# A change to a kernel

A Trainium2 kernel in raw Bass. Each change is traced through the code before it is run; then its result is given, and at the end why.

## The inputs

From the reference program:

~~~python
kernel_name = 'mk_vit_tower_cls_d2_tok_img1024_r4_85040b'
~~~

The reference program's inputs, by name, type and shape:

~~~text
x: float32 [32, 3, 96, 96]
cls_tok: float32 [1, 1, 256]
L0_tok_cls_token: float32 [1, 1, 256]
L0_tok_cls_pos_embedding: float32 [1, 1, 256]
L0_tok_ln1_g: float32 [768]
L0_tok_ln1_b: float32 [768]
L0_tok_W: float32 [768, 256]
L0_tok_bias: float32 [256]
L0_tok_ln2_g: float32 [256]
L0_tok_ln2_b: float32 [256]
L0_attn_w_attn: float32 [768, 256]
L0_attn_w_proj: float32 [256, 256]
L0_ffn_weight: float32 [256, 256]
L0_ffn_aux_weight1: float32 [256, 256]
L0_ffn_aux_weight2: float32 [256, 256]
L0_ffn_bias: float32 [256]
L1_attn_Wq: float32 [256, 256]
L1_attn_bq: float32 [256]
L1_attn_Wk: float32 [256, 256]
L1_attn_bk: float32 [256]
L1_attn_Wv: float32 [256, 256]
L1_attn_bv: float32 [256]
L1_attn_Wo: float32 [256, 256]
L1_attn_bo: float32 [256]
L1_attn_head_mask: float32 [16]
L1_ffn_Wg: float32 [256, 16]
L1_ffn_bg: float32 [16]
L1_ffn_W1: float32 [16, 256, 1024]
L1_ffn_b1: float32 [16, 1024]
L1_ffn_W2: float32 [16, 1024, 256]
L1_ffn_b2: float32 [16, 256]
~~~

## The kernel

This version passes the check below. Parts that the changes do not touch are left out, as marked.

~~~python
import functools
from contextlib import ExitStack
import numpy as np
import concourse.bass as bass
from concourse import mybir
F32 = mybir.dt.float32
BF16 = mybir.dt.bfloat16
U32 = mybir.dt.uint32
ALU = mybir.AluOpType
ACT = mybir.ActivationFunctionType
AX = mybir.AxisListType
NIMG, CH, IMG, PATCH, DIM = 32, 3, 96, 16, 256
HP = IMG // PATCH
SEQ = HP * HP + 2
NTOK = NIMG * SEQ
HEADS, HD = 16, 16
KC = DIM // 128
PC = CH * PATCH * PATCH // 128
TILE_IMGS = 3
TROWS = TILE_IMGS * SEQ
TILES = -(-NIMG // TILE_IMGS)
GROUP_IMGS = 6
GCOLS = GROUP_IMGS * SEQ
GROUPS = -(-NIMG // GROUP_IMGS)
PAIRS = NIMG // 2
PCOLS = 2 * SEQ
BROW = 64
PROWS = BROW + SEQ
HSTART = [0, 3, 6, 9, 12, 13]
VW = HD + 1
EXP, HID = 16, 1024
ROW = 2 * DIM + 2
HC = HID // 128
CAP = -(-NTOK // EXP)
ECOLS = 96
GROWS = 80
XBUF = 1280
XNB = 3
VIMGS = 12
XROWS = 128
XGROUPS = [(0, 1), (1, 2), (2, 4), (4, 7), (7, 11)]
XG = 3
SLOTS = 4
EPS = 1e-5
MAGIC = 12582912.0
NEG = -1.0e30
DROP = 65536.0
TAB = {"ident": 128, "head": 8, "quarter": 4, "block": HEADS, "upto": TROWS, "iota": EXP, "ids": TILES, "pos": DIM}
COLS = {"g1": PC, "be1": PC, "bq": KC, "bk": KC, "bv": KC, "gate": KC * EXP, "b1": EXP * HC}
LIVE_ROWS = ["L0_tok_bias", "L0_ffn_bias", "L1_attn_bo", "L1_ffn_bg", "L1_attn_head_mask"]
def constants():
# ... lines 52 to 58 left out
        at = 2 if h == HEADS - 1 else h % 3
# ... lines 60 to 72 left out
    pos = np.tile(one, (TILE_IMGS, 1)).astype(np.float32)
    parts = {"ident": np.eye(128, dtype=np.float32), "head": head, "quarter": quarter, "block": block, "upto": upto, "iota": iota, "ids": ids, "pos": pos}
    tab = np.zeros((128, sum(TAB.values())), np.float32)
    at = 0
    for name, width in TAB.items():
# ... lines 78 to 83 left out
def score_order(w):
    f, r, i, d = np.meshgrid(np.arange(KC), np.arange(2), np.arange(4), np.arange(HD), indexing="ij")
    return w[..., ((8 * r + 4 * f + i) * HD + d).reshape(-1)]
def by_rows(w):
    return np.ascontiguousarray(w.reshape(-1, 128, w.shape[-1]).transpose(1, 0, 2).reshape(128, -1))
def laid_out(inputs):
# ... lines 90 to 98 left out
    gain, add, cls_pos = [np.zeros((XROWS, DIM), np.float32) for _ in range(3)]
    for a in range(TILE_IMGS):
        at = a * SEQ
# ... lines 102 to 108 left out
    return {
# ... lines 110 to 118 left out
        "in_w1": inputs["L1_ffn_W1"], "in_w2": inputs["L1_ffn_W2"], "in_b2": inputs["L1_ffn_b2"]}
def rows(t):
    return min(TROWS, NTOK - t * TROWS)
def cols(t):
    return slice(t * TROWS, t * TROWS + rows(t))
def gcols(g):
    return slice(g * GCOLS, min((g + 1) * GCOLS, NTOK))
def bc(ap, axis, n):
    v = ap.unsqueeze(axis)
    shape = list(v.shape)
    shape[axis] = n
    return v.to_broadcast(shape)
PAIR, TILE, LAYER, EAGER = 7.41, 13.26, 122.3, 311.95
GOAL = {"xs": -93.1, "cs": -310.0, "bs": -102.8, "asum": 15.0, "qs": -223.3, "fB": -96.3, "fW": 10.1, "wo": 45.6, "bo": -63.5,
# ... lines 133 to 135 left out
COST = {"pe": {"cs": 3.5, "bs": 2.6, "qs": 0.3, "fB": 1.75, "fW": 1.75, "bo": 0.9, "tok": 2.62, "lnt": 0.36, "qk": 3.12, "v": 0.88, "s0": 0.85, "s1": 0.62,
# ... lines 137 to 142 left out
HANDOVER = {"pe": 0.22, "dve": 0.1, "act": 0.12, "pool": 0.12, "sp": 3.0}
ARRIVES = {("pe", "cs"): 6.0, ("pe", "bs"): 6.0, ("dve", "asum"): 10.0, ("dve", "wo"): 25.0, ("pe", "fB"): 22.0}
XARRIVES = [8.5, 11.0, 15.0, 20.0, 26.0]
EMPTIES = {"cs": "dve", "bs": "dve", "qs": "dve", "fB": "act", "fW": "act", "bo": "dve", "tok": "dve", "lnt": "act", "ot": "act", "proj": "dve",
           "ffn": "dve", "log": "dve", "cnt": "dve", "v": "act", "qk": "act"}
STATS = ("xs", "tok", "lns")
def last_pair(t):
    return min((TILE_IMGS * t + TILE_IMGS - 1) // 2, PAIRS - 1)
def needs():
    after = {}
    def step(engine, kind, l, n, *before):
        after[(engine, kind, l, n)] = list(before)
    def pair(engine, kind, m):
        return [(engine, kind) + divmod(m, PAIRS)] if m >= 0 else []
# ... lines 157 to 200 left out
    for m in range(4 * SLOTS):
# ... lines 202 to 242 left out
    after = needs()
    engines = list(COST)
    orders = {e: [] for e in engines}
# ... lines 246 to 248 left out
    norms, stats, uses, xns = [], [], [], []
# ... lines 250 to 259 left out
        before = list(after[s])
# ... lines 261 to 267 left out
        at = max(free[e], ARRIVES.get((e, kind), 0.0))
# ... lines 269 to 279 left out
        at, s, name = min(chosen, key=lambda c: c[0])
# ... lines 281 to 297 left out
def order(engine):
    return plan()[engine]
def tower(nc, i, k, out):
    tasks = order("pe")
    uses = {}
# ... lines 303 to 323 left out
    xbuf = nc.dram_tensor("expert_in", [XBUF, ROW], F32, kind="Internal").ap()
    with ExitStack() as ctx:
        def sb(name, shape, dt=F32):
            return ctx.enter_context(nc.sbuf_tensor(name, shape, dt))
        def sem(name):
            return ctx.enter_context(nc.semaphore(name))
        def carve(arena, sizes):
            at, found = 0, []
            for s in sizes:
                found.append(arena[:, at:at + s])
                at += s
            return found
        early = sb("early", [128, 19584])
# ... lines 337 to 342 left out
        w1s = [s[:, 0:2048].rearrange("p (k n) -> p k n", k=KC) for s in slot]
        w2s = [s[:, 2048:4096].rearrange("p (c n) -> p c n", c=HC) for s in slot]
        mid = sb("mid", [128, 14312])
# ... lines 346 to 348 left out
        P = P_.rearrange("p (b h n) -> p b h n", b=2, h=HEADS)
# ... lines 350 to 356 left out
        xe_, xeT_, hT_, ysb_, b2B_ = carve(mid, [EXP * ROW, EXP * KC * ECOLS, 2 * HC * CAP, 2 * DIM, 2 * DIM])
        xe = xe_.rearrange("p (e n) -> p e n", e=EXP)
        xeT = xeT_.rearrange("p (e k n) -> p e k n", e=EXP, k=KC)
        hT = hT_.rearrange("p (b c n) -> p b c n", b=2, c=HC)
        ysb = ysb_.rearrange("p (b n) -> p b n", b=2)
        b2B = b2B_.rearrange("p (b n) -> p b n", b=2)
        tokens = sb("tokens", [TROWS, TILES, ROW])
# ... lines 364 to 371 left out
        attn0 = sb("attn0", [128, 4 * KC * DIM])
        attn1 = sb("attn1", [128, 4 * KC * DIM])
        qkvT, wqkvT = [w[:, 0:3 * KC * DIM].rearrange("p (k n) -> p k n", k=KC) for w in (attn0, attn1)]
        projT, woT = [w[:, 3 * KC * DIM:4 * KC * DIM].rearrange("p (k n) -> p k n", k=KC) for w in (attn0, attn1)]
        ffnW = sb("ffnW", [128, KC, DIM])
        cols_ = sb("cols", [128, sum(COLS.values())])
        g1, be1, bq, bk, bv, gateW_, b1T = carve(cols_, COLS.values())
        gateW = gateW_.rearrange("p (k n) -> p k n", k=KC)
        tab = sb("tab", [128, sum(TAB.values())])
        ident, headm, quarterm, blockm, upto, iota, ids, addA = carve(tab, TAB.values())
# ... lines 382 to 406 left out
        idf = sb("idf", [TROWS, TILES])
# ... lines 408 to 410 left out
        pos = sb("pos", [TROWS, 2])
        drop = sb("drop", [TROWS, 1])
        base = sb("base", [TROWS, 2])
        sloti = sb("sloti", [TROWS, TILES], U32)
        idx = sb("idx", [CAP, 2], U32)
        bank = [ctx.enter_context(nc.psum_tensor(f"bank{b}", [128, 1024], F32)) for b in range(4)]
# ... lines 417 to 419 left out
        G = [bank[3][:, 0:512], bank[3][:, 512:1024], bank[2][:, 0:512]]
        Hp = [bank[0][:, :].rearrange("p (f n) -> p f n", f=2), bank[1][:, :].rearrange("p (f n) -> p f n", f=2)]
        Yp = [G[2], Op]
# ... lines 423 to 430 left out
        km_ready, vb_ready = sem("km_ready"), sem("vb_ready")
        v_spread = [sem("v_spread0"), sem("v_spread1")]
        s_full, p_ready, p_exp, pt_full, pt_ready = sem("s_full"), sem("p_ready"), sem("p_exp"), sem("pt_full"), sem("pt_ready")
        o_full, on_ready = sem("o_full"), sem("on_ready")
        bo_added, tanh_ready, neg_ready, oh_ready, se_ready = (
            sem("bo_added"), sem("tanh_ready"), sem("neg_ready"), sem("oh_ready"), sem("se_ready"))
        slots_ready, scattered, pad_zero, ohs_ready = sem("slots_ready"), sem("scattered"), sem("pad_zero"), sem("ohs_ready")
        xe_loaded = [sem(f"xe_loaded{j}") for j in range(-(-EXP // XG))]
        xe_full, xe_free = [sem("xe_full0"), sem("xe_full1")], [sem("xe_free0"), sem("xe_free1")]
        w1_here, w2_here = [sem(f"w1_here{s}") for s in range(SLOTS)], [sem(f"w2_here{s}") for s in range(SLOTS)]
        w1_used = [sem(f"w1_used{s}") for s in range(SLOTS)]
        hid_full, hid_act, hid_dve = [[sem(f"{n}{b}") for b in range(2)] for n in ("hid_full", "hid_act", "hid_dve")]
        y_full, y_taken, r_ready, r_stored, b2_here = [[sem(f"{n}{b}") for b in range(2)] for n in ("y_full", "y_taken", "r_ready", "r_stored", "b2_here")]
        stored = sem("stored")
        dve_done, pool_done = sem("dve_done"), sem("pool_done")
        def chain(eng, s):
            count = [0]
            def link(ins):
                count[0] += 1
                ins.then_inc(s, 1)
                eng.wait_ge(s, count[0])
            return link
        def v_spread_count(u):
            return sum(16 * 3 * (rows(v % TILES) // SEQ) for v in range(u % 2, u + 1, 2))
        def v3(image, count):
            at = image % VIMGS
            half = v3a if at < 6 else v3b
            return half[:, at % 6:at % 6 + count, :]
        def g_use(n):
            return n % 3, n // 3
        def emptied(eng, n):
            b, g = g_use(n)
            eng.wait_ge(g_free[b], g + 1)
        def half_w1(queue, s, e, half):
            queue.dma_start(w1s[s][:, half, :], i["in_w1"][e, half * 128:(half + 1) * 128, :].rearrange("e p n -> p (e n)")).then_inc(w1_here[s], 16)
        def half_w2(queue, s, e, half):
            at = slice(half * HC // 2, (half + 1) * HC // 2)
            queue.dma_start(w2s[s][:, at, :], i["in_w2"][e, half * HID // 2:(half + 1) * HID // 2, :].rearrange("e (c p) n -> p (e c) n", p=128)).then_inc(w2_here[s], 16)
        first_loads = [(load, s, half) for s in range(SLOTS) for load in (half_w1, half_w2) for half in range(2)]
        out_rows = out.rearrange("b s n -> (b s) n")
        block = ctx.enter_context(nc.Block())
        @block.sync
        def _(sp):
            def by_feature(j):
                t0, t1 = XGROUPS[j]
                sp.dma_start(xT_[:, t0 * PC * TROWS:t1 * PC * TROWS], i["in_xf"][:, t0 * PC * TROWS:t1 * PC * TROWS]).then_inc(l_xf[j], 16)
            sp.dma_start(tokW.rearrange("p k n -> p (k n)"), i["in_tokw"]).then_inc(l_tokw, 16)
            by_feature(0)
            sp.dma_start(attn0[:, :], i["in_attn0"]).then_inc(l_attn0, 16)
            by_feature(1)
            by_feature(2)
            sp.dma_start(maskb[:, :], k["k_mask"]).then_inc(l_mask, 16)
            by_feature(3)
            by_feature(4)
            sp.dma_start(temp_[:, 0:3 * KC * DIM], i["in_ffn0"]).then_inc(l_ffn0, 16)
            sp.dma_start(attn1[:, :], i["in_attn1"]).then_inc(l_attn1, 16)
            sp.dma_start(xbuf.rearrange("(p r) n -> p (r n)", p=128), k["k_empty"]).then_inc(l_zero, 16)
            for kind, l, n in order("sp"):
                m = l * TILES + n + 1
                first = 2 * PAIRS * l + TILE_IMGS * n
                count = rows(n) // SEQ
                emptied(sp, uses[(kind, l, n)])
                if m == 3:
                    emptied(sp, uses[("fW", 0, 0)])
                if first + count > VIMGS:
                    sp.wait_ge(vb_ready, (first + count - 1 - VIMGS) // 2 + 1)
                for a in range(count):
                    for j in range(3):
                        sp.dma_start(v3(first + a, 1)[j * SEQ:(j + 1) * SEQ, 0, :], vt[a * SEQ:(a + 1) * SEQ, (m - 1) % 2, :]).then_inc(v_spread[(m - 1) % 2], 16)
            for t in range(TILES):
                emptied(sp, uses[("proj", 1, t)])
                sp.dma_start(out_rows[cols(t), :], h[0:rows(t), t, :]).then_inc(stored, 16)
            sp.wait_ge(scattered, 16 * TILES)
            for e in range(0, EXP, 2):
                sp.dma_start(xe[0:GROWS, e, :], xbuf[e * CAP:e * CAP + GROWS, :]).then_inc(xe_loaded[e // XG], 16)
            with sp.Fori(1, EXP // SLOTS) as it:
                for s in range(SLOTS):
                    sp.wait_ge(w1_used[s], it)
                    for half in range(2):
                        half_w1(sp, s, bass.ds(it * SLOTS + s, 1), half)
                    sp.wait_ge(y_full[s % 2], it * (SLOTS // 2) + s // 2 - 1)
                    for half in range(2):
                        half_w2(sp, s, bass.ds(it * SLOTS + s, 1), half)
        @block.gpsimd
        def _(pool):
# ... lines 516 to 529 left out
            for kind, l, n in order("pool"):
# ... lines 531 to 568 left out
                elif kind == "scat":
# ... lines 570 to 572 left out
                    eng.indirect_dma_start(out=xbuf[0:NTOK, :], out_offset=bass.IndirectOffsetOnAxis(ap=sloti[0:r, n:n + 1], axis=0),
                                           in_=tokens[0:r, n, :], in_offset=None, bounds_check=NTOK - 1, oob_is_err=False).then_inc(scattered, 16)
            pool.wait_ge(o_full, 2 * PAIRS)
            eng.memset(xeT[:, :, :, CAP:ECOLS], 0.0).then_inc(pad_zero, 1)
            for b in range(2):
                pool.dma_start(b2B[0:CAP, b, :], i["in_b2"][b, :].partition_broadcast(CAP)).then_inc(b2_here[b], 16)
            pool.wait_ge(stored, 16 * TILES)
            def results(b):
                eng.indirect_dma_start(out=out_rows, out_offset=bass.IndirectOffsetOnAxis(ap=idx[:, b:b + 1], axis=0), in_=ysb[0:CAP, b, :],
                                       in_offset=None, bounds_check=NTOK - 1, oob_is_err=False).then_inc(r_stored[b], 16)
            with pool.Fori(0, EXP // 2 - 1) as it:
                for b in range(2):
                    pool.wait_ge(r_ready[b], it + 1)
                    pool.dma_start(b2B[0:CAP, b, :], i["in_b2"][bass.ds(it * 2 + b + 2, 1), :].rearrange("e n -> (e n)").partition_broadcast(CAP)
                                   ).then_inc(b2_here[b], 16)
                    results(b)
            for b in range(2):
                pool.wait_ge(r_ready[b], EXP // 2)
                results(b)
            for b in range(2):
                pool.wait_ge(r_stored[b], 16 * EXP // 2)
        @block.tensor
        def _(pe):
            mm, tr = nc.tensor.matmul, nc.tensor.transpose
            def take(n):
                b, m = g_use(n)
                if m:
                    pe.wait_ge(g_free[b], m)
                return G[b], g_full[b]
# ... lines 602 to 749 left out
            def transpose(j):
                pe.wait_ge(xe_loaded[j], 16 * min(XG, EXP - XG * j))
                if j >= 2:
                    pe.wait_ge(xe_free[j % 2], j // 2)
                for e in range(XG * j, min(XG * j + XG, EXP)):
                    for kc in range(KC):
                        at = ((e - XG * j) * KC + kc) * CAP
                        ins = tr(G[j % 2][:, at:at + CAP], xe[0:CAP, e, DIM + kc * 128:DIM + kc * 128 + 128], ident[0:CAP, 0:CAP])
                ins.then_inc(xe_full[j % 2], 1)
            def transposed(j):
                pe.wait_ge(xe_free[j % 2], j // 2 + 1)
# ... lines 761 to 763 left out
            transpose(1)
            pe.wait_ge(pad_zero, 1)
            def experts(it, first=False):
                for s in range(SLOTS):
                    b = s % 2
                    if first and s % XG == 0:
                        transposed(s // XG)
                    pe.wait_ge(w1_here[s], it * 32 + 32)
                    if not first or s >= 2:
                        pe.wait_ge(hid_act[b], it * 2 + s // 2)
                        pe.wait_ge(hid_dve[b], it * 2 + s // 2)
                    for c in range(HC):
                        for kc in range(KC):
                            ins = mm(Hp[b][:, c // 4, (c % 4) * ECOLS:(c % 4 + 1) * ECOLS], w1s[s][:, kc, c * 128:c * 128 + 128],
                                     xeT[:, bass.ds(it * SLOTS + s, 1), kc, :].rearrange("p e n -> p (e n)"), start=kc == 0, stop=kc == KC - 1)
                        if c == HC // 2 - 1:
                            ins.then_inc(hid_full[b], 1)
                    ins.then_inc(hid_full[b], 1)
                    pe.wait_ge(w2_here[s], it * 32 + 32)
                    if not first or s >= 2:
                        pe.wait_ge(y_taken[b], it * 2 + s // 2)
                    for c in range(HC):
                        if c == 0:
                            pe.wait_ge(hid_act[b], it * 2 + s // 2 + 1)
                        if c == HC // 2:
                            pe.wait_ge(hid_dve[b], it * 2 + s // 2 + 1)
                        ins = mm(Yp[b][0:CAP, 0:DIM], hT[:, b, c, :], w2s[s][:, c, :], start=c == 0, stop=c == HC - 1)
                        if c == 0:
                            ins.then_inc(w1_used[s], 1)
                    ins.then_inc(y_full[b], 1)
                    if first and s < 2:
                        transpose(2 * s + 2)
                        transpose(2 * s + 3)
            experts(0, first=True)
            for j in range(2, 6):
                transposed(j)
            with pe.Fori(1, EXP // SLOTS) as it:
                experts(it)
        @block.scalar
        def _(act):
            eng = nc.scalar
            def by_token(j):
                t0, t1 = XGROUPS[j]
                act.dma_start(xt_[:, t0 * PC * 128:t1 * PC * 128], i["in_xt"][:, t0 * PC * 128:t1 * PC * 128]).then_inc(l_xt[j], 16)
# ... lines 808 to 817 left out
            for kind, l, n in order("act"):
# ... lines 819 to 861 left out
                elif kind == "w":
                    if n == 0:
                        emptied(act, uses[("tok", 0, TILES - 1)])
                    load, s, half = first_loads[n]
                    load(act, s, slice(s, s + 1), half)
                elif kind == "log":
# ... lines 868 to 870 left out
                    eng.activation(ex[0:rows(n), :], lg[0:rows(n), n % 2, :], ACT.Exp, bias=nmx[0:rows(n), n % 2:n % 2 + 1],
                                   accum_out=se[0:rows(n), n:n + 1]).then_inc(se_ready, 1)
            act.wait_ge(scattered, 16 * TILES)
            for e in range(1, EXP, 2):
                act.dma_start(xe[0:GROWS, e, :], xbuf[e * CAP:e * CAP + GROWS, :]).then_inc(xe_loaded[e // XG], 16)
            def empty_group(j):
                act.wait_ge(xe_full[j % 2], j // 2 + 1)
                ne = min(XG, EXP - XG * j)
                eng.copy(xeT[:, XG * j:XG * j + ne, :, 0:CAP], G[j % 2][:, 0:ne * KC * CAP].rearrange("p (e k n) -> p e k n", k=KC, n=CAP)).then_inc(xe_free[j % 2], 1)
            empty_group(0)
            def hidden(it, first=False):
                for b in range(2):
                    act.wait_ge(hid_full[b], it * 2 + 1)
                    if not first:
                        act.wait_ge(y_full[b], it)
                    for c in range(HC // 2):
                        ins = eng.activation(hT[:, b, c, :], Hp[b][:, 0, c * ECOLS:c * ECOLS + CAP], ACT.Relu, bias=b1T[:, bass.ds((it * 2 + b) * HC + c, 1)])
                    ins.then_inc(hid_act[b], 1)
                    if first:
                        empty_group(2 * b + 2)
            hidden(0, first=True)
            with act.Fori(1, EXP // 2) as it:
                hidden(it)
        @block.vector
        def _(dve):
# ... lines 896 to 898 left out
            def stats(src, r, j):
                q = normed[0] % 2
                normed[0] += 1
                if normed[0] > 2:
                    dve.wait_ge(mv_ready, sum(normed) - 2)
                link(eng.bn_stats(st[0:r, q, :], src))
                eng.bn_aggr(mv[0:r, j, :], st[0:r, q, :]).then_inc(mv_ready, 1)
            done = {}
            for kind, l, n in order("dve"):
# ... lines 908 to 1016 left out
                elif kind == "log":
# ... lines 1018 to 1028 left out
                    eng.tensor_scalar(base[0:r, q:q + 1], idf[0:r, n:n + 1], float(CAP), -1.0, ALU.mult, ALU.add)
                elif kind == "cnt":
# ... lines 1031 to 1040 left out
                    link(eng.tensor_scalar(drop[0:r, :], pos[0:r, q:q + 1], CAP + 0.5, DROP, ALU.is_gt, ALU.mult))
                    eng.scalar_tensor_tensor(out=sloti[0:r, n:n + 1], in0=pos[0:r, q:q + 1], scalar=drop[0:r, :], in1=base[0:r, q:q + 1],
                                             op0=ALU.add, op1=ALU.add).then_inc(slots_ready, 1)
            def empty_group(j):
                dve.wait_ge(xe_full[j % 2], j // 2 + 1)
                ne = min(XG, EXP - XG * j)
                eng.tensor_copy(xeT[:, XG * j:XG * j + ne, :, 0:CAP], G[j % 2][:, 0:ne * KC * CAP].rearrange("p (e k n) -> p e k n", k=KC, n=CAP)).then_inc(xe_free[j % 2], 1)
            empty_group(1)
            def hidden(it, first=False):
                for b in range(2):
                    dve.wait_ge(hid_full[b], it * 2 + 2)
                    if not first:
                        dve.wait_ge(y_full[b], it)
                    for c in range(HC // 2, HC):
                        ins = eng.tensor_scalar(hT[:, b, c, :], Hp[b][:, 1, (c - 4) * ECOLS:(c - 4) * ECOLS + CAP], b1T[:, bass.ds((it * 2 + b) * HC + c, 1)], 0.0,
                                                ALU.add, ALU.max)
                    ins.then_inc(hid_dve[b], 1)
                    dve.wait_ge(y_full[b], it + 1)
                    dve.wait_ge(b2_here[b], it * 16 + 16)
                    if not first:
                        dve.wait_ge(r_stored[b], it * 16)
                    e = it * 2 + b
                    slots = xe[0:CAP, bass.ds(e, 1), :].rearrange("p e n -> p (e n)")
                    eng.tensor_tensor(ysb[0:CAP, b, :], Yp[b][0:CAP, 0:DIM], b2B[0:CAP, b, :], ALU.add).then_inc(y_taken[b], 1)
                    dve.wait_ge(y_taken[b], it + 1)
                    eng.scalar_tensor_tensor(out=ysb[0:CAP, b, :], in0=ysb[0:CAP, b, :], scalar=slots[:, 2 * DIM + 1:ROW], in1=slots[:, 0:DIM], op0=ALU.mult, op1=ALU.add)
                    eng.tensor_copy(idx[:, b:b + 1], slots[:, 2 * DIM:2 * DIM + 1]).then_inc(r_ready[b], 1)
                    if first:
                        empty_group(2 * b + 3)
            hidden(0, first=True)
            with dve.Fori(1, EXP // 2) as it:
                hidden(it)
def kernel(**inputs):
    import numpy as _np
    import concourse.bacc as _bacc
    from concourse.bass_utils import run_bass_kernel_spmd as _run
    nc = _bacc.Bacc("TRN2", target_bir_lowering=False, num_devices=1)
    arrays, args, tables = {}, {}, {}
    for name, a in laid_out({n: _np.asarray(a) for n, a in inputs.items()}).items():
        arrays[name] = a = _np.ascontiguousarray(a)
        args[name] = nc.dram_tensor(name, a.shape, mybir.dt.from_np(a.dtype), kind="ExternalInput").ap()
    for name, a in constants().items():
        arrays[name] = a
        tables[name] = nc.dram_tensor(name, a.shape, mybir.dt.from_np(a.dtype), kind="ExternalInput").ap()
    out = nc.dram_tensor("out", (NIMG, SEQ, DIM), F32, kind="ExternalOutput").ap()
    tower(nc, args, tables, out)
    r = _run(nc, [arrays], core_ids=[0])
    return r.results[0]["out"]
~~~

## The check

Each version is built for the chip and then run in the instruction-level simulator with its race detector on. The run must end, and the outputs must be finite and agree with the reference within bounds. A version can fail by a data race, a semaphore race, a deadlock, NaN or inf, wrong values, a read of memory that it has not written, or a refusal by the build. The simulator fills memory that was never written with NaN and refuses most reads of bytes that still belong to an earlier tile.

## Change 1, to the kernel above

~~~diff
--- before.py
+++ after.py
@@ -32,14 +32,15 @@
 ROW = 2 * DIM + 2
 HC = HID // 128
 CAP = -(-NTOK // EXP)
-ECOLS = 96
-GROWS = 80
-XBUF = 1280
+MAIN, LATE = 64, 32
+ECOLS = MAIN + LATE
+XTILES = EXP * ECOLS // 128
+XBUF = XTILES * 128
+W2_SLOTS, H_SLOTS = 6, 6
 XNB = 3
 VIMGS = 12
 XROWS = 128
 XGROUPS = [(0, 1), (1, 2), (2, 4), (4, 7), (7, 11)]
-XG = 3
 SLOTS = 4
 EPS = 1e-5
 MAGIC = 12582912.0
@@ -116,13 +117,18 @@
             column("L0_tok_ln1_g", PC), column("L0_tok_ln1_b", PC), qk_bias("L1_attn_bq"), qk_bias("L1_attn_bk"), column("L1_attn_bv", KC),
             by_rows(inputs["L1_ffn_Wg"]), inputs["L1_ffn_b1"].reshape(EXP * HC, 128).T], 1)),
         "in_live": row(LIVE_ROWS), "in_gain": gain, "in_table": np.concatenate([add, cls_pos], 1),
-        "in_w1": inputs["L1_ffn_W1"], "in_w2": inputs["L1_ffn_W2"], "in_b2": inputs["L1_ffn_b2"]}
+        "in_w1": inputs["L1_ffn_W1"], "in_w2": inputs["L1_ffn_W2"],
+        "in_b2": np.concatenate([np.repeat(inputs["L1_ffn_b2"].reshape(-1, 128 // n, DIM), n, 1).transpose(1, 0, 2).reshape(128, -1) for n in (MAIN, LATE)], 1)}
 def rows(t):
     return min(TROWS, NTOK - t * TROWS)
 def cols(t):
     return slice(t * TROWS, t * TROWS + rows(t))
 def gcols(g):
     return slice(g * GCOLS, min((g + 1) * GCOLS, NTOK))
+def pair_tile(p):
+    return p + (p + 1) // 2
+def late_tile(g):
+    return 3 * g + 1
 def bc(ap, axis, n):
     v = ap.unsqueeze(axis)
     shape = list(v.shape)
@@ -198,6 +204,7 @@
         step("dve", "cnt", 0, t, ("pe", "cnt", 0, t), ("act", "log", 0, t))
         step("pool", "cnt", 0, t, ("dve", "log", 0, t), *([("dve", "cnt", 0, t - 1)] if t else []))
         step("pool", "scat", 0, t, ("dve", "cnt", 0, t))
+    step("act", "w", 0, 4 * SLOTS, ("pe", "proj", 0, TILES - 1))
     for m in range(4 * SLOTS):
         step("act", "w", 0, m, ("dve", "tok", 0, TILES - 1))
     for l in range(2):
@@ -354,12 +361,10 @@
         table = kT_[:, 0:2 * DIM]
         gain = sb("gain", [128, DIM])
         g2B = gain[0:TROWS, :]
-        xe_, xeT_, hT_, ysb_, b2B_ = carve(mid, [EXP * ROW, EXP * KC * ECOLS, 2 * HC * CAP, 2 * DIM, 2 * DIM])
-        xe = xe_.rearrange("p (e n) -> p e n", e=EXP)
+        xe_, xeT_, hT_ = carve(mid, [XTILES * ROW, EXP * KC * ECOLS, H_SLOTS * HC * ECOLS])
+        xe = xe_.rearrange("p (t n) -> p t n", t=XTILES)
         xeT = xeT_.rearrange("p (e k n) -> p e k n", e=EXP, k=KC)
-        hT = hT_.rearrange("p (b c n) -> p b c n", b=2, c=HC)
-        ysb = ysb_.rearrange("p (b n) -> p b n", b=2)
-        b2B = b2B_.rearrange("p (b n) -> p b n", b=2)
+        hT = hT_.rearrange("p (b c n) -> p b c n", b=H_SLOTS, c=HC)
         tokens = sb("tokens", [TROWS, TILES, ROW])
         h, xnd = tokens[:, :, 0:DIM], tokens[:, :, DIM:2 * DIM]
         ids = sb("ids", [TROWS, TILES])
@@ -373,6 +378,9 @@
         attn1 = sb("attn1", [128, 4 * KC * DIM])
         qkvT, wqkvT = [w[:, 0:3 * KC * DIM].rearrange("p (k n) -> p k n", k=KC) for w in (attn0, attn1)]
         projT, woT = [w[:, 3 * KC * DIM:4 * KC * DIM].rearrange("p (k n) -> p k n", k=KC) for w in (attn0, attn1)]
+        w2s += [w.rearrange("p (c n) -> p c n", c=HC) for w in (early[:, 4096 * SLOTS:4096 * SLOTS + 2048], attn1[:, :])]
+        b2_late = early[:, 4096 * SLOTS + 2048:4096 * SLOTS + 2048 + EXP * LATE // 128 * DIM]
+        b2_pair = attn0[:, :]
         ffnW = sb("ffnW", [128, KC, DIM])
         cols_ = sb("cols", [128, sum(COLS.values())])
         g1, be1, bq, bk, bv, gateW_, b1T = carve(cols_, COLS.values())
@@ -411,8 +419,10 @@
         pos = sb("pos", [TROWS, 2])
         drop = sb("drop", [TROWS, 1])
         base = sb("base", [TROWS, 2])
+        shift = sb("shift", [TROWS, 2])
+        late = sb("late", [TROWS, 1])
         sloti = sb("sloti", [TROWS, TILES], U32)
-        idx = sb("idx", [CAP, 2], U32)
+        idx = sb("idx", [128, XTILES], U32)
         bank = [ctx.enter_context(nc.psum_tensor(f"bank{b}", [128, 1024], F32)) for b in range(4)]
         Sp = bank[0][:, :].rearrange("p (f n) -> p f n", f=2)
         PTp = bank[1][:, :].rearrange("p (f n) -> p f n", f=2)
@@ -435,12 +445,12 @@
         bo_added, tanh_ready, neg_ready, oh_ready, se_ready = (
             sem("bo_added"), sem("tanh_ready"), sem("neg_ready"), sem("oh_ready"), sem("se_ready"))
         slots_ready, scattered, pad_zero, ohs_ready = sem("slots_ready"), sem("scattered"), sem("pad_zero"), sem("ohs_ready")
-        xe_loaded = [sem(f"xe_loaded{j}") for j in range(-(-EXP // XG))]
-        xe_full, xe_free = [sem("xe_full0"), sem("xe_full1")], [sem("xe_free0"), sem("xe_free1")]
-        w1_here, w2_here = [sem(f"w1_here{s}") for s in range(SLOTS)], [sem(f"w2_here{s}") for s in range(SLOTS)]
-        w1_used = [sem(f"w1_used{s}") for s in range(SLOTS)]
+        xe_loaded = [sem(f"xe_loaded{t}") for t in range(XTILES)]
+        pair_turned, late_turned, pair_taken, late_taken = sem("pair_turned"), sem("late_turned"), sem("pair_taken"), sem("late_taken")
+        w1_here, w2_here = [sem(f"w1_here{s}") for s in range(SLOTS)], [sem(f"w2_here{s}") for s in range(W2_SLOTS)]
         hid_full, hid_act, hid_dve = [[sem(f"{n}{b}") for b in range(2)] for n in ("hid_full", "hid_act", "hid_dve")]
-        y_full, y_taken, r_ready, r_stored, b2_here = [[sem(f"{n}{b}") for b in range(2)] for n in ("y_full", "y_taken", "r_ready", "r_stored", "b2_here")]
+        pair_full, late_full, pair_summed, late_summed = sem("pair_full"), sem("late_full"), sem("pair_summed"), sem("late_summed")
+        b2_here, r_stored = [sem("b2_pair_here"), sem("b2_late_here")], sem("r_stored")
         stored = sem("stored")
         dve_done, pool_done = sem("dve_done"), sem("pool_done")
         def chain(eng, s):
@@ -462,12 +472,13 @@
             b, g = g_use(n)
             eng.wait_ge(g_free[b], g + 1)
         def half_w1(queue, s, e, half):
-            queue.dma_start(w1s[s][:, half, :], i["in_w1"][e, half * 128:(half + 1) * 128, :].rearrange("e p n -> p (e n)")).then_inc(w1_here[s], 16)
+            queue.dma_start(w1s[s][:, half, :], i["in_w1"][e, half * 128:(half + 1) * 128, :]).then_inc(w1_here[s], 16)
         def half_w2(queue, s, e, half):
             at = slice(half * HC // 2, (half + 1) * HC // 2)
-            queue.dma_start(w2s[s][:, at, :], i["in_w2"][e, half * HID // 2:(half + 1) * HID // 2, :].rearrange("e (c p) n -> p (e c) n", p=128)).then_inc(w2_here[s], 16)
+            queue.dma_start(w2s[s][:, at, :], i["in_w2"][e, half * HID // 2:(half + 1) * HID // 2, :].rearrange("(c p) n -> p c n", p=128)).then_inc(w2_here[s], 16)
         first_loads = [(load, s, half) for s in range(SLOTS) for load in (half_w1, half_w2) for half in range(2)]
         out_rows = out.rearrange("b s n -> (b s) n")
+        xrow = {pair_tile(p): p for p in range(EXP // 2)} | {late_tile(g): EXP // 2 + g for g in range(EXP // 4)}
         block = ctx.enter_context(nc.Block())
         @block.sync
         def _(sp):
@@ -501,16 +512,26 @@
                 emptied(sp, uses[("proj", 1, t)])
                 sp.dma_start(out_rows[cols(t), :], h[0:rows(t), t, :]).then_inc(stored, 16)
             sp.wait_ge(scattered, 16 * TILES)
-            for e in range(0, EXP, 2):
-                sp.dma_start(xe[0:GROWS, e, :], xbuf[e * CAP:e * CAP + GROWS, :]).then_inc(xe_loaded[e // XG], 16)
-            with sp.Fori(1, EXP // SLOTS) as it:
-                for s in range(SLOTS):
-                    sp.wait_ge(w1_used[s], it)
-                    for half in range(2):
-                        half_w1(sp, s, bass.ds(it * SLOTS + s, 1), half)
-                    sp.wait_ge(y_full[s % 2], it * (SLOTS // 2) + s // 2 - 1)
-                    for half in range(2):
-                        half_w2(sp, s, bass.ds(it * SLOTS + s, 1), half)
+            for t in range(0, XTILES, 2):
+                sp.dma_start(xe[:, t, :], xbuf[128 * xrow[t]:128 * xrow[t] + 128, :]).then_inc(xe_loaded[t], 16)
+            def second(e):
+                for half in range(2):
+                    half_w2(sp, e % W2_SLOTS, e, half)
+            sp.wait_ge(vb_ready, 2 * PAIRS)
+            second(4)
+            second(5)
+            sp.dma_start(b2_late, i["in_b2"][:, EXP * MAIN // 128 * DIM:]).then_inc(b2_here[1], 16)
+            for e in range(EXP - SLOTS):
+                sp.wait_ge(hid_full[e % 2], e // 2 * 2 + 2)
+                for half in range(2):
+                    half_w1(sp, e % SLOTS, e + SLOTS, half)
+                if e >= 4 and e % 4 == 0:
+                    sp.wait_ge(late_full, e // 4)
+                    for n in range(e + 2, e + 6):
+                        second(n)
+            sp.wait_ge(late_full, 3)
+            second(14)
+            second(15)
         @block.gpsimd
         def _(pool):
             link = chain(pool, pool_done)
@@ -570,27 +591,18 @@
                     r = rows(n)
                     pool.wait_ge(slots_ready, n + 1)
                     pool.wait_ge(l_zero, 16)
-                    eng.indirect_dma_start(out=xbuf[0:NTOK, :], out_offset=bass.IndirectOffsetOnAxis(ap=sloti[0:r, n:n + 1], axis=0),
-                                           in_=tokens[0:r, n, :], in_offset=None, bounds_check=NTOK - 1, oob_is_err=False).then_inc(scattered, 16)
-            pool.wait_ge(o_full, 2 * PAIRS)
-            eng.memset(xeT[:, :, :, CAP:ECOLS], 0.0).then_inc(pad_zero, 1)
-            for b in range(2):
-                pool.dma_start(b2B[0:CAP, b, :], i["in_b2"][b, :].partition_broadcast(CAP)).then_inc(b2_here[b], 16)
+                    eng.indirect_dma_start(out=xbuf, out_offset=bass.IndirectOffsetOnAxis(ap=sloti[0:r, n:n + 1], axis=0),
+                                           in_=tokens[0:r, n, :], in_offset=None, bounds_check=XBUF - 1, oob_is_err=False).then_inc(scattered, 16)
             pool.wait_ge(stored, 16 * TILES)
-            def results(b):
-                eng.indirect_dma_start(out=out_rows, out_offset=bass.IndirectOffsetOnAxis(ap=idx[:, b:b + 1], axis=0), in_=ysb[0:CAP, b, :],
-                                       in_offset=None, bounds_check=NTOK - 1, oob_is_err=False).then_inc(r_stored[b], 16)
-            with pool.Fori(0, EXP // 2 - 1) as it:
-                for b in range(2):
-                    pool.wait_ge(r_ready[b], it + 1)
-                    pool.dma_start(b2B[0:CAP, b, :], i["in_b2"][bass.ds(it * 2 + b + 2, 1), :].rearrange("e n -> (e n)").partition_broadcast(CAP)
-                                   ).then_inc(b2_here[b], 16)
-                    results(b)
-            for b in range(2):
-                pool.wait_ge(r_ready[b], EXP // 2)
-                results(b)
-            for b in range(2):
-                pool.wait_ge(r_stored[b], 16 * EXP // 2)
+            def results(t, summed, n):
+                pool.wait_ge(summed, n)
+                eng.indirect_dma_start(out=out_rows, out_offset=bass.IndirectOffsetOnAxis(ap=idx[:, t:t + 1], axis=0), in_=xe[:, t, 0:DIM],
+                                       in_offset=None, bounds_check=NTOK - 1, oob_is_err=False).then_inc(r_stored, 16)
+            for g in range(EXP // 4):
+                results(pair_tile(2 * g), pair_summed, 2 * g + 1)
+                results(pair_tile(2 * g + 1), pair_summed, 2 * g + 2)
+                results(late_tile(g), late_summed, g + 1)
+            pool.wait_ge(r_stored, 16 * XTILES)
         @block.tensor
         def _(pe):
             mm, tr = nc.tensor.matmul, nc.tensor.transpose
@@ -747,58 +759,67 @@
                         pe.wait_ge(ohs_ready, n)
                         ins = mm(ps[0:r, 0:EXP], ones[0:TROWS, 0:r], ohs[:, n % 2, :], start=False, stop=True)
                     ins.then_inc(full, 1)
+            def turn(ps, t):
+                pe.wait_ge(xe_loaded[t], 16)
+                for kc in range(KC):
+                    ins = tr(ps[:, kc * 128:(kc + 1) * 128], xe[:, t, DIM + kc * 128:DIM + kc * 128 + 128], ident)
+                return ins
             def transpose(j):
-                pe.wait_ge(xe_loaded[j], 16 * min(XG, EXP - XG * j))
                 if j >= 2:
-                    pe.wait_ge(xe_free[j % 2], j // 2)
-                for e in range(XG * j, min(XG * j + XG, EXP)):
+                    pe.wait_ge(pair_taken, j - 1)
+                turn(G[j % 2], pair_tile(j)).then_inc(pair_turned, 1)
+                if j % 2 == 0:
+                    if j >= 4:
+                        pe.wait_ge(late_taken, j // 2 - 1)
+                    turn(Yp[j // 2 % 2], late_tile(j // 2)).then_inc(late_turned, 1)
+            def first_half(e):
+                b = e % 2
+                pe.wait_ge(pair_taken, e // 2 + 1)
+                pe.wait_ge(late_taken, e // 4 + 1)
+                pe.wait_ge(w1_here[e % SLOTS], 32 * (e // SLOTS + 1))
+                if e >= 2:
+                    pe.wait_ge(hid_act[b], e // 2)
+                    pe.wait_ge(hid_dve[b], e // 2)
+                for c in range(HC):
                     for kc in range(KC):
-                        at = ((e - XG * j) * KC + kc) * CAP
-                        ins = tr(G[j % 2][:, at:at + CAP], xe[0:CAP, e, DIM + kc * 128:DIM + kc * 128 + 128], ident[0:CAP, 0:CAP])
-                ins.then_inc(xe_full[j % 2], 1)
-            def transposed(j):
-                pe.wait_ge(xe_free[j % 2], j // 2 + 1)
+                        ins = mm(Hp[b][:, c // 4, (c % 4) * ECOLS:(c % 4 + 1) * ECOLS], w1s[e % SLOTS][:, kc, c * 128:c * 128 + 128], xeT[:, e, kc, :],
+                                 start=kc == 0, stop=kc == KC - 1)
+                    if c % 4 == 3:
+                        ins.then_inc(hid_full[b], 1)
+            def second_half(experts, ps, width, at):
+                for e in experts:
+                    pe.wait_ge(w2_here[e % W2_SLOTS], 32 * (e // W2_SLOTS + 1))
+                    pe.wait_ge(hid_act[e % 2], e // 2 + 1)
+                    pe.wait_ge(hid_dve[e % 2], e // 2 + 1)
+                for c in range(HC):
+                    for a, e in enumerate(experts):
+                        ins = mm(ps[a * width:(a + 1) * width, 0:DIM], hT[:, e % H_SLOTS, c, at:at + width], w2s[e % W2_SLOTS][:, c, :], start=c == 0, stop=c == HC - 1)
+                return ins
+            def pair(p):
+                if p < 2:
+                    pe.wait_ge(late_taken, p + 3)
+                else:
+                    pe.wait_ge(pair_summed, p - 1)
+                second_half((2 * p, 2 * p + 1), Yp[p % 2], MAIN, 0).then_inc(pair_full, 1)
+            def lates(g):
+                pe.wait_ge(pair_taken, EXP // 2)
+                if g >= 2:
+                    pe.wait_ge(late_summed, g - 1)
+                second_half(range(4 * g, 4 * g + 4), G[g % 2], LATE, MAIN).then_inc(late_full, 1)
             for use in last_uses:
                 emptied(pe, use)
             transpose(0)
-            transpose(1)
-            pe.wait_ge(pad_zero, 1)
-            def experts(it, first=False):
-                for s in range(SLOTS):
-                    b = s % 2
-                    if first and s % XG == 0:
-                        transposed(s // XG)
-                    pe.wait_ge(w1_here[s], it * 32 + 32)
-                    if not first or s >= 2:
-                        pe.wait_ge(hid_act[b], it * 2 + s // 2)
-                        pe.wait_ge(hid_dve[b], it * 2 + s // 2)
-                    for c in range(HC):
-                        for kc in range(KC):
-                            ins = mm(Hp[b][:, c // 4, (c % 4) * ECOLS:(c % 4 + 1) * ECOLS], w1s[s][:, kc, c * 128:c * 128 + 128],
-                                     xeT[:, bass.ds(it * SLOTS + s, 1), kc, :].rearrange("p e n -> p (e n)"), start=kc == 0, stop=kc == KC - 1)
-                        if c == HC // 2 - 1:
-                            ins.then_inc(hid_full[b], 1)
-                    ins.then_inc(hid_full[b], 1)
-                    pe.wait_ge(w2_here[s], it * 32 + 32)
-                    if not first or s >= 2:
-                        pe.wait_ge(y_taken[b], it * 2 + s // 2)
-                    for c in range(HC):
-                        if c == 0:
-                            pe.wait_ge(hid_act[b], it * 2 + s // 2 + 1)
-                        if c == HC // 2:
-                            pe.wait_ge(hid_dve[b], it * 2 + s // 2 + 1)
-                        ins = mm(Yp[b][0:CAP, 0:DIM], hT[:, b, c, :], w2s[s][:, c, :], start=c == 0, stop=c == HC - 1)
-                        if c == 0:
-                            ins.then_inc(w1_used[s], 1)
-                    ins.then_inc(y_full[b], 1)
-                    if first and s < 2:
-                        transpose(2 * s + 2)
-                        transpose(2 * s + 3)
-            experts(0, first=True)
-            for j in range(2, 6):
-                transposed(j)
-            with pe.Fori(1, EXP // SLOTS) as it:
-                experts(it)
+            for e in range(EXP):
+                first_half(e)
+                for j in (2 * e + 1, 2 * e + 2):
+                    if j < EXP // 2:
+                        transpose(j)
+                if e >= 2 and e % 2 == 0:
+                    pair(e // 2 - 1)
+                if e >= 4 and e % 4 == 0:
+                    lates(e // 4 - 1)
+            pair(EXP // 2 - 1)
+            lates(EXP // 4 - 1)
         @block.scalar
         def _(act):
             eng = nc.scalar
@@ -862,8 +883,12 @@
                 elif kind == "w":
                     if n == 0:
                         emptied(act, uses[("tok", 0, TILES - 1)])
-                    load, s, half = first_loads[n]
-                    load(act, s, slice(s, s + 1), half)
+                    if n < len(first_loads):
+                        load, s, half = first_loads[n]
+                        load(act, s, s, half)
+                    else:
+                        emptied(act, uses[("proj", 0, TILES - 1)])
+                        act.dma_start(b2_pair, i["in_b2"][:, 0:EXP * MAIN // 128 * DIM]).then_inc(b2_here[0], 16)
                 elif kind == "log":
                     act.wait_ge(neg_ready, n + 1)
                     if n:
@@ -871,26 +896,23 @@
                     eng.activation(ex[0:rows(n), :], lg[0:rows(n), n % 2, :], ACT.Exp, bias=nmx[0:rows(n), n % 2:n % 2 + 1],
                                    accum_out=se[0:rows(n), n:n + 1]).then_inc(se_ready, 1)
             act.wait_ge(scattered, 16 * TILES)
-            for e in range(1, EXP, 2):
-                act.dma_start(xe[0:GROWS, e, :], xbuf[e * CAP:e * CAP + GROWS, :]).then_inc(xe_loaded[e // XG], 16)
-            def empty_group(j):
-                act.wait_ge(xe_full[j % 2], j // 2 + 1)
-                ne = min(XG, EXP - XG * j)
-                eng.copy(xeT[:, XG * j:XG * j + ne, :, 0:CAP], G[j % 2][:, 0:ne * KC * CAP].rearrange("p (e k n) -> p e k n", k=KC, n=CAP)).then_inc(xe_free[j % 2], 1)
-            empty_group(0)
-            def hidden(it, first=False):
-                for b in range(2):
-                    act.wait_ge(hid_full[b], it * 2 + 1)
-                    if not first:
-                        act.wait_ge(y_full[b], it)
-                    for c in range(HC // 2):
-                        ins = eng.activation(hT[:, b, c, :], Hp[b][:, 0, c * ECOLS:c * ECOLS + CAP], ACT.Relu, bias=b1T[:, bass.ds((it * 2 + b) * HC + c, 1)])
-                    ins.then_inc(hid_act[b], 1)
-                    if first:
-                        empty_group(2 * b + 2)
-            hidden(0, first=True)
-            with act.Fori(1, EXP // 2) as it:
-                hidden(it)
+            for t in range(1, XTILES, 2):
+                act.dma_start(xe[:, t, :], xbuf[128 * xrow[t]:128 * xrow[t] + 128, :]).then_inc(xe_loaded[t], 16)
+            def take_pair(j):
+                act.wait_ge(pair_turned, j + 1)
+                eng.copy(xeT[:, 2 * j:2 * j + 2, :, 0:MAIN].rearrange("p e k n -> p k e n"),
+                         G[j % 2][:, 0:KC * 128].rearrange("p (k e n) -> p k e n", k=KC, e=2)).then_inc(pair_taken, 1)
+            take_pair(0)
+            for e in range(EXP):
+                act.wait_ge(hid_full[e % 2], e // 2 * 2 + 1)
+                if e >= H_SLOTS:
+                    act.wait_ge(late_full, (e - H_SLOTS) // 4 + 1)
+                for c in range(HC // 2):
+                    ins = eng.activation(hT[:, e % H_SLOTS, c, :], Hp[e % 2][:, 0, c * ECOLS:(c + 1) * ECOLS], ACT.Relu, bias=b1T[:, e * HC + c:e * HC + c + 1])
+                ins.then_inc(hid_act[e % 2], 1)
+                for j in (2 * e + 1, 2 * e + 2):
+                    if j < EXP // 2:
+                        take_pair(j)
         @block.vector
         def _(dve):
             link = chain(dve, dve_done)
@@ -1026,7 +1048,8 @@
                     link(eng.max_index(ti[0:r, q, :], top[0:r, q, :], lg[0:r, q, :]))
                     link(eng.tensor_copy(idf[0:r, n:n + 1], ti[0:r, q, 0:1]))
                     eng.tensor_scalar(oh[0:r, n, :], iota[0:r, :], idf[0:r, n:n + 1], None, ALU.is_equal).then_inc(oh_ready, 1)
-                    eng.tensor_scalar(base[0:r, q:q + 1], idf[0:r, n:n + 1], float(CAP), -1.0, ALU.mult, ALU.add)
+                    eng.tensor_scalar(base[0:r, q:q + 1], idf[0:r, n:n + 1], float(MAIN), -1.0, ALU.mult, ALU.add)
+                    eng.tensor_scalar(shift[0:r, q:q + 1], idf[0:r, n:n + 1], float(LATE - MAIN), float(EXP * MAIN - MAIN), ALU.mult, ALU.add)
                 elif kind == "cnt":
                     q = n % 2
                     dve.wait_ge(se_ready, n + 1)
@@ -1038,38 +1061,50 @@
                     eng.tensor_tensor(ohc[0:r, :], oh[0:r, n, :], G[b][0:r, 0:EXP], ALU.mult).then_inc(g_free[b], 1)
                     dve.wait_ge(g_free[b], g + 1)
                     link(eng.tensor_reduce(pos[0:r, q:q + 1], ohc[0:r, :], AX.X, ALU.add))
-                    link(eng.tensor_scalar(drop[0:r, :], pos[0:r, q:q + 1], CAP + 0.5, DROP, ALU.is_gt, ALU.mult))
-                    eng.scalar_tensor_tensor(out=sloti[0:r, n:n + 1], in0=pos[0:r, q:q + 1], scalar=drop[0:r, :], in1=base[0:r, q:q + 1],
+                    eng.tensor_scalar(drop[0:r, :], pos[0:r, q:q + 1], CAP + 0.5, DROP, ALU.is_gt, ALU.mult)
+                    eng.tensor_scalar(late[0:r, :], pos[0:r, q:q + 1], MAIN + 0.5, shift[0:r, q:q + 1], ALU.is_gt, ALU.mult)
+                    link(eng.tensor_tensor(base[0:r, q:q + 1], base[0:r, q:q + 1], pos[0:r, q:q + 1], ALU.add))
+                    eng.scalar_tensor_tensor(out=sloti[0:r, n:n + 1], in0=late[0:r, :], scalar=drop[0:r, :], in1=base[0:r, q:q + 1],
                                              op0=ALU.add, op1=ALU.add).then_inc(slots_ready, 1)
-            def empty_group(j):
-                dve.wait_ge(xe_full[j % 2], j // 2 + 1)
-                ne = min(XG, EXP - XG * j)
-                eng.tensor_copy(xeT[:, XG * j:XG * j + ne, :, 0:CAP], G[j % 2][:, 0:ne * KC * CAP].rearrange("p (e k n) -> p e k n", k=KC, n=CAP)).then_inc(xe_free[j % 2], 1)
-            empty_group(1)
-            def hidden(it, first=False):
-                for b in range(2):
-                    dve.wait_ge(hid_full[b], it * 2 + 2)
-                    if not first:
-                        dve.wait_ge(y_full[b], it)
-                    for c in range(HC // 2, HC):
-                        ins = eng.tensor_scalar(hT[:, b, c, :], Hp[b][:, 1, (c - 4) * ECOLS:(c - 4) * ECOLS + CAP], b1T[:, bass.ds((it * 2 + b) * HC + c, 1)], 0.0,
-                                                ALU.add, ALU.max)
-                    ins.then_inc(hid_dve[b], 1)
-                    dve.wait_ge(y_full[b], it + 1)
-                    dve.wait_ge(b2_here[b], it * 16 + 16)
-                    if not first:
-                        dve.wait_ge(r_stored[b], it * 16)
-                    e = it * 2 + b
-                    slots = xe[0:CAP, bass.ds(e, 1), :].rearrange("p e n -> p (e n)")
-                    eng.tensor_tensor(ysb[0:CAP, b, :], Yp[b][0:CAP, 0:DIM], b2B[0:CAP, b, :], ALU.add).then_inc(y_taken[b], 1)
-                    dve.wait_ge(y_taken[b], it + 1)
-                    eng.scalar_tensor_tensor(out=ysb[0:CAP, b, :], in0=ysb[0:CAP, b, :], scalar=slots[:, 2 * DIM + 1:ROW], in1=slots[:, 0:DIM], op0=ALU.mult, op1=ALU.add)
-                    eng.tensor_copy(idx[:, b:b + 1], slots[:, 2 * DIM:2 * DIM + 1]).then_inc(r_ready[b], 1)
-                    if first:
-                        empty_group(2 * b + 3)
-            hidden(0, first=True)
-            with dve.Fori(1, EXP // 2) as it:
-                hidden(it)
+            def take_late(g):
+                dve.wait_ge(late_turned, g + 1)
+                eng.tensor_copy(xeT[:, 4 * g:4 * g + 4, :, MAIN:ECOLS].rearrange("p e k n -> p k e n"),
+                                Yp[g % 2][:, 0:KC * 128].rearrange("p (k e n) -> p k e n", k=KC, e=4)).then_inc(late_taken, 1)
+            def residual(t, b2):
+                dve.wait_ge(xe_loaded[t], 16)
+                eng.tensor_copy(idx[:, t:t + 1], xe[:, t, 2 * DIM:2 * DIM + 1])
+                link(eng.scalar_tensor_tensor(out=xe[:, t, 0:DIM], in0=b2, scalar=xe[:, t, 2 * DIM + 1:ROW], in1=xe[:, t, 0:DIM], op0=ALU.mult, op1=ALU.add))
+            def result(t, ps, summed):
+                ins = eng.scalar_tensor_tensor(out=xe[:, t, 0:DIM], in0=ps[:, 0:DIM], scalar=xe[:, t, 2 * DIM + 1:ROW], in1=xe[:, t, 0:DIM], op0=ALU.mult, op1=ALU.add)
+                ins.then_inc(summed, 1)
+            def pair(p):
+                dve.wait_ge(pair_full, p + 1)
+                result(pair_tile(p), Yp[p % 2], pair_summed)
+            def lates(g):
+                dve.wait_ge(late_full, g + 1)
+                result(late_tile(g), G[g % 2], late_summed)
+            take_late(0)
+            for e in range(EXP):
+                dve.wait_ge(hid_full[e % 2], e // 2 * 2 + 2)
+                if e >= H_SLOTS:
+                    dve.wait_ge(late_full, (e - H_SLOTS) // 4 + 1)
+                for c in range(HC // 2, HC):
+                    ins = eng.tensor_scalar(hT[:, e % H_SLOTS, c, :], Hp[e % 2][:, 1, (c - 4) * ECOLS:(c - 3) * ECOLS], b1T[:, e * HC + c:e * HC + c + 1], 0.0, ALU.add, ALU.max)
+                ins.then_inc(hid_dve[e % 2], 1)
+                if e < EXP // 4 - 1:
+                    take_late(e + 1)
+                if e % 2 == 1:
+                    dve.wait_ge(b2_here[0], 16)
+                    residual(pair_tile(e // 2), b2_pair[:, e // 2 * DIM:(e // 2 + 1) * DIM])
+                if e % 4 == 3:
+                    dve.wait_ge(b2_here[1], 16)
+                    residual(late_tile(e // 4), b2_late[:, e // 4 * DIM:(e // 4 + 1) * DIM])
+                if e >= 2 and e % 2 == 0:
+                    pair(e // 2 - 1)
+                if e >= 4 and e % 4 == 0:
+                    lates(e // 4 - 1)
+            pair(EXP // 2 - 1)
+            lates(EXP // 4 - 1)
 def kernel(**inputs):
     import numpy as _np
     import concourse.bacc as _bacc
~~~

### Trace

1. Hunks in order.
- Constants: MAIN=64, LATE=32, ECOLS=96, XTILES=12, XBUF=1536, six w2 slots and six hT slots. GROWS and XG go.
- `in_b2` becomes repeated bias rows; `pair_tile` and `late_tile` are added.
- `needs`: one more act step, "w" 16, after proj 0.
- Carve of `mid`: xe by tile, xeT, hT with six buffers. ysb and b2B go.
- `w2s` gains part of `early` and all of `attn1`; `b2_late` sits in `early`, `b2_pair` in `attn0`.
- New `shift`, `late`, wider `idx`; new semaphores.
- half_w1/half_w2 take an integer expert.
- SP, Pool, PE, ACT and DVE tails are rewritten and unrolled; the routing arithmetic changes.

2. Sizes. SEQ=38, NTOK=1216, CAP=76. `mid`: 12·514=6168, plus 16·2·96=3072, plus 6·8·96=4608, is 13848 of 14312. `early`: 16384+2048=18432, plus 4·256=1024, is 19456 of 19584. `attn0` and `attn1` hold 2048 each; b2_pair needs 8·256=2048 and w2 needs 8·256=2048. New SBUF is about 52 bytes. The semaphore count goes from 38 to 39 for the replaced groups. All fit.

3. Slot arithmetic. Base is 64·id−1, shift is −32·id+960, pos starts at 1. Pos 64 gives 64·id+63; pos 65 gives 64·id−1+65−32·id+960 = 32·id+1024. Expert 15, pos 76: 1515, below 1536. Pos 77 adds 65536 and is dropped by `bounds_check=XBUF - 1`. Tile maps: pairs 0,2,3,5,6,8,9,11 and lates 1,4,7,10 cover 0..11; xrow gives pair p rows 128p (experts 2p, 2p+1) and late g rows 1024+128g (experts 4g..4g+3). Consistent.

4. Do `drop` and `late`, no longer linked, reach the final op stale? `link(eng.tensor_tensor(base...))` waits on a later DVE instruction's completion. The Trainium skill calls the VectorE queue strict FIFO, and that link stands between them and the reader, with one DVE op between as well. Both read pos after its own link. Shift and base come from the log task, with the pos link between. Closed.

5. Are all xe rows defined? `xbuf.rearrange("(p r) n -> p (r n)", p=128)` with r=12 covers 1536 rows if k_empty is sized by XBUF; constants is partly left out. Scatters wait l_zero, and reads wait `scattered`.

6. Transposes. [128,128] with the full ident; ps columns are kc·128 + token. take_pair splits as k,e=2,n=64; take_late as k,e=4,n=32. Together all 96 columns of xeT are written. transpose(0) fills G[0] and Yp[0]. PE e=0 does j=1, j=2 (late 1 in Yp[1]); e=1 j=3, 4 (late 2 in Yp[0], waits late_taken 1); e=2 j=5, 6 (late 3 in Yp[1], waits 2); e=3 j=7. G[j%2] waits pair_taken j−1, which covers j−2. DVE takes late 0 first, then 1, 2, 3 after hidden 0, 1, 2. ACT takes pair 0, then 1,2 / 3,4 / 5,6 / 7. No cycle.

7. Does pair(0) overwrite Yp[0] before late 2 is taken? It waits late_taken 3, meaning lates 0..2; DVE reaches that after hidden(1). pair(1) waits 4, reached after hidden(2). pair(2) waits pair_summed 1, the last user of Yp[0]. lates(0) and lates(1) wait pair_taken 8; lates(2) waits late_summed 1. Closed by these waits.

8. Accumulation groups interleave in one bank: `for a, e in enumerate(experts)` with start at c==0. Pair outputs are partitions 0..63 and 64..127, lates 0,32,64,96. The Trainium skill says start clears bits only on the 32-partition quadrants written, and that groups in different quadrants are independent. Column tile positions 0/32/64/96 are legal there. All 128 partitions get written before DVE reads. Hp groups share a bank, but each c finishes before the next starts; four use 384 of 512 columns.

9. Hidden buffers. hid_full gets two increments per expert: ACT waits odd, DVE even, in different banks. first_half(2) waits hid_act/hid_dve 1. hT slot for e=6 waits late_full 1, when experts 0..3 are finished, their pairs earlier in PE order. e=10 waits 2 (4..7), e=14 waits 3 (8..11). lates(0) runs at PE e=4, lates(1) at 8, lates(2) at 12, before each writer needs it. PE e=8 needs hidden 6,7, which need only late_full 1. No cycle.

10. Weights. w1 e+4 is issued after hid_full of e is complete, so all reads ended; w1_here expects 32·(e//4+1). w2: slots 4,5 load after scattered and vb_ready 32. At SP e=4, late_full 1 admits 6..9 into slots 0..3. At e=8, late_full 2 admits 10..13 into 4,5,0,1, whose old experts 4..7 are done. Last, late_full 3 admits 14,15 into 2,3, old 8,9. PE wants 6,7 at e=8, 10,11 at e=12, 12,13 at e=14, 14,15 after the loop. Slot 0 expects 32, 64, 96, each fill begun after the previous wait. Nothing blocks.

11. Overwritten weights. attn1 is filled after `scattered`, which follows the layer-1 projections. attn0 is filled after `emptied(act, uses[("proj", 0, TILES - 1)])`; layer-0 qkv and earlier projections precede on PE's in-order queue. The plan that places this step is partly left out; its recorded need is the PE projection, earlier than the wait. vb_ready is incremented in unseen lines; SP's existing waits climb to 26 across both layers, and 32 is the pair total.

12. Results. residual makes b2·gate+x and is linked; result adds psum·gate, one PSUM input, [128,1] scalar. residual(pair 0) is at e=1, result at 2; late 0 at e=3, result at 4; pair 7 and late 3 at e=15, results after. In-place xe columns 0:256 do not meet the transposes' columns 256:512. idx is copied before the linked op, so pair_summed covers it. The b2 layout repeats each row 64 or 32 times in expert order, matching partitions.

13. Removed blocks. pad memset went with o_full; all users of mid are finished before `scattered`, and xeT/hT writes follow xe_loaded through PE. r_ready/b2B waits go with the buffers. Pool still waits `stored` before overwriting rows, and at the end 16·12. Scatter targets are disjoint, empty rows relying on k_empty's index as before.

14. Weighing: no fault follows from the printed lines. Riskiest is the new interleaved pair/late accumulation into reused Yp and G, closed by `pe.wait_ge(late_taken, p + 3)` and the quadrant rule. Residual doubt lies in the unseen plan, the full extent of Op and the attn0 load's place. The forecast is a pass.

Verdict before the run: it passes the check (chance of passing: 81 in 100).

### Result

The version passed the check. It also gave the right result on a Trainium2 chip.

## Why change 1 passed

A near version failed with a data race:

~~~text
PsumBankConflict: PSUM bank conflict (core 0): Activation READ(bank3) and the earlier DVE READ(bank3) both use PSUM bank 6, partitions 0-31, and nothing orders them: the earlier instruction is DVE instruction #583 and engine Activation is only synchronized with DVE instructions through #582.
Prior Instruction I-5742 : DVE TensorCopy wait:S[xe_turned]>=1 out=[dt.float32@mid_set+6232:[[14312, 128], [96, 2], [192, 4], [1, 32]]] in=[dt.float32@bank3_set+256:[[1024, 128], [1, 256]]]  update:S[late_taken]++1
[cut]
~~~

From that version to this one:

~~~diff
--- before.py
+++ after.py
@@ -447,5 +447,5 @@
         slots_ready, scattered, pad_zero, ohs_ready = sem("slots_ready"), sem("scattered"), sem("pad_zero"), sem("ohs_ready")
         xe_loaded = [sem(f"xe_loaded{t}") for t in range(XTILES)]
-        xe_turned, pair_taken, late_taken = sem("xe_turned"), sem("pair_taken"), sem("late_taken")
+        pair_turned, late_turned, pair_taken, late_taken = sem("pair_turned"), sem("late_turned"), sem("pair_taken"), sem("late_taken")
         w1_here, w2_here = [sem(f"w1_here{s}") for s in range(SLOTS)], [sem(f"w2_here{s}") for s in range(W2_SLOTS)]
         hid_full, hid_act, hid_dve = [[sem(f"{n}{b}") for b in range(2)] for n in ("hid_full", "hid_act", "hid_dve")]
@@ -760,13 +760,17 @@
                         ins = mm(ps[0:r, 0:EXP], ones[0:TROWS, 0:r], ohs[:, n % 2, :], start=False, stop=True)
                     ins.then_inc(full, 1)
+            def turn(ps, t):
+                pe.wait_ge(xe_loaded[t], 16)
+                for kc in range(KC):
+                    ins = tr(ps[:, kc * 128:(kc + 1) * 128], xe[:, t, DIM + kc * 128:DIM + kc * 128 + 128], ident)
+                return ins
             def transpose(j):
                 if j >= 2:
                     pe.wait_ge(pair_taken, j - 1)
-                    pe.wait_ge(late_taken, (j - 2) // 2 + 1)
-                for x, t in enumerate([pair_tile(j)] + [late_tile(j // 2)] * (j % 2 == 0)):
-                    pe.wait_ge(xe_loaded[t], 16)
-                    for kc in range(KC):
-                        ins = tr(G[j % 2][:, (x * KC + kc) * 128:(x * KC + kc + 1) * 128], xe[:, t, DIM + kc * 128:DIM + kc * 128 + 128], ident)
-                ins.then_inc(xe_turned, 1)
+                turn(G[j % 2], pair_tile(j)).then_inc(pair_turned, 1)
+                if j % 2 == 0:
+                    if j >= 4:
+                        pe.wait_ge(late_taken, j // 2 - 1)
+                    turn(Yp[j // 2 % 2], late_tile(j // 2)).then_inc(late_turned, 1)
             def first_half(e):
                 b = e % 2
@@ -793,5 +797,7 @@
                 return ins
             def pair(p):
-                if p >= 2:
+                if p < 2:
+                    pe.wait_ge(late_taken, p + 3)
+                else:
                     pe.wait_ge(pair_summed, p - 1)
                 second_half((2 * p, 2 * p + 1), Yp[p % 2], MAIN, 0).then_inc(pair_full, 1)
@@ -894,5 +900,5 @@
                 act.dma_start(xe[:, t, :], xbuf[128 * xrow[t]:128 * xrow[t] + 128, :]).then_inc(xe_loaded[t], 16)
             def take_pair(j):
-                act.wait_ge(xe_turned, j + 1)
+                act.wait_ge(pair_turned, j + 1)
                 eng.copy(xeT[:, 2 * j:2 * j + 2, :, 0:MAIN].rearrange("p e k n -> p k e n"),
                          G[j % 2][:, 0:KC * 128].rearrange("p (k e n) -> p k e n", k=KC, e=2)).then_inc(pair_taken, 1)
@@ -1062,7 +1068,7 @@
                                              op0=ALU.add, op1=ALU.add).then_inc(slots_ready, 1)
             def take_late(g):
-                dve.wait_ge(xe_turned, 2 * g + 1)
+                dve.wait_ge(late_turned, g + 1)
                 eng.tensor_copy(xeT[:, 4 * g:4 * g + 4, :, MAIN:ECOLS].rearrange("p e k n -> p k e n"),
-                                G[0][:, KC * 128:2 * KC * 128].rearrange("p (k e n) -> p k e n", k=KC, e=4)).then_inc(late_taken, 1)
+                                Yp[g % 2][:, 0:KC * 128].rearrange("p (k e n) -> p k e n", k=KC, e=4)).then_inc(late_taken, 1)
             def residual(t, b2):
                 dve.wait_ge(xe_loaded[t], 16)
~~~

The easiest break was in the new transposes. For even `j`, `transpose(j)` turns a pair tile and a late tile, and ACT's `take_pair` and DVE's `take_late` empty them in parallel, with nothing ordering one against the other.

In the near version, `transpose(0)` put both tiles in `G[0]`: the pair in columns 0:256 and the late tile in columns 256:512. A single `xe_turned` released both readers. The message shows the DVE copy waiting `S[xe_turned]>=1` and reading `bank3_set+256`, with destination `mid_set+6232`, which is 6168+64. That is `take_late(0)`. The cut Activation read is likely `take_pair(0)`, because the next turn into `G[0]` waited for `late_taken`. Disjoint columns do not help. The message applies the rule per PSUM bank and partitions, and the Trainium skill's PSUM page says a ScalarE read beside a VectorE read of one bank and quadrant collides.

Here `turn(Yp[j // 2 % 2], late_tile(j // 2)).then_inc(late_turned, 1)` puts late tiles outside the `G[0]` and `G[1]` banks. `Yp[0]` is `bank[2][:, 0:512]`; the definition of `Op` is left out.

The move makes the late tiles share banks with the pair outputs. `pe.wait_ge(late_taken, p + 3)` keeps pairs 0 and 1 from overwriting lates 2 and 3. Late outputs in `G` wait for `pair_taken` 8, after ACT's last read there.

The trace in hindsight. The forecast was right. Steps 6 and 7 decided it: they place pairs in `G` and lates in `Yp`, and close the reuse with `late_taken` 3 and 4, `pair_taken` 8 and the summed counts. All of these recount correctly. The trace never asks whether ACT and DVE read one bank in the transpose phase, which is the risk the near run exposes; its facts answer it without saying so. Step 14 ranks interleaved accumulation as the riskiest place instead. Steps 5, 11 and 13 lean on left-out lines: the `k_empty` contents, the plan's placement of the `attn0` load, the `vb_ready` increments and the earlier users of `mid`. The simulator and chip passes settle those doubts, and that of `Op`, for this version's outcome.

To carry over. When a change lets ScalarE and VectorE empty PSUM in parallel on one signal, check that their reads lie in different banks or quadrants, since disjoint columns and read-only access do not protect them. When one reader's data moves to another bank, recheck that bank's next writer.
